# A change to a kernel

A Trainium2 kernel in raw Bass. Each change is traced through the code before it is run; then its result is given, and at the end why.

## The inputs

From the reference program:

~~~python
kernel_name = 'mk_adj_resnorm_d2_adj_r2_2effc1'
_drawn_inputs = setup_inputs
def setup_inputs(seed: int=0):
    np.random.seed(seed)
    _w = jnp.asarray
    def _rec_inputs():
        import jax
        import jax.numpy as jnp
        _gk = jax.random.key(seed)
        x = -0.000929 + 1 * jax.random.normal(jax.random.fold_in(_gk, 1), (8192, 64), jnp.float32)
        _w = (1.0 + jnp.arange(8192, dtype=jnp.float32)) ** (-0.5)
        _w = _w / _w.mean()
        _pij = jnp.clip(0.00195312 * _w[:, None] * _w[None, :], 0.0, 1.0)
        _a = jax.random.uniform(jax.random.fold_in(_gk, 2), (8192, 8192)) < _pij
        _a = jnp.logical_or(_a, jnp.eye(8192, dtype=bool))
        _af = _a.astype(jnp.float32)
        _af = _af * jax.random.uniform(jax.random.fold_in(_gk, 3), (8192, 8192), jnp.float32, 0.05, 1)
        adj = _af
        return (x, adj)
    x, adj = _rec_inputs()
    def _L0_gnn_setup():
        import jax, jax.numpy as jnp
        import numpy as np
        P_DROP = 0.1
        key = jax.random.key(seed)
        k1, k2, k3 = jax.random.split(key, 3)
        N, D = (8192, 64)
        x = jax.random.normal(k1, (N, D), dtype=jnp.float32)
        adj = jax.random.uniform(k2, (N, N), dtype=jnp.float32)
        u = jax.random.uniform(k3, (N, D), dtype=jnp.float32)
        return {'x': x, 'adj': adj, 'u': u}
    _L0_gnn_all = _L0_gnn_setup()
    _L0_gnn_in = {k: v for k, v in _L0_gnn_all.items() if k in ('u',)}
    del _L0_gnn_all
    def _L1_gnn_setup():
        import jax, jax.numpy as jnp
        import numpy as np
        N, D_IN, D_OUT = (8192, 64, 64)
        AVG_DEG = 32.0
        L2_EPS = 1e-12
        key = jax.random.key(seed)
        kx, ka, kw, kb = jax.random.split(key, 4)
        X = jax.random.normal(kx, (N, D_IN), dtype=jnp.float32)
        adj = (jax.random.uniform(ka, (N, N)) < AVG_DEG / N).astype(jnp.float32)
        bound = 1.0 / np.sqrt(2 * D_IN)
        W = jax.random.uniform(kw, (2 * D_IN, D_OUT), dtype=jnp.float32, minval=-bound, maxval=bound)
        b = jax.random.uniform(kb, (D_OUT,), dtype=jnp.float32, minval=-bound, maxval=bound)
        return {'X': X, 'adj': adj, 'W': W, 'b': b}
    _L1_gnn_all = _L1_gnn_setup()
    _L1_gnn_in = {k: v for k, v in _L1_gnn_all.items() if k in ('W', 'b')}
    del _L1_gnn_all
    return {'x': x, 'adj': adj, 'L0_gnn_u': _L0_gnn_in['u'], 'L1_gnn_W': _L1_gnn_in['W'], 'L1_gnn_b': _L1_gnn_in['b']}
def setup_inputs(seed=0):
    import zlib
    import numpy as np
    out = dict(_drawn_inputs(seed))
    spreads = {}
    factors = {'L1_gnn_b': 3.594}
    for name, (base, spread) in spreads.items():
        noise = np.random.default_rng([zlib.crc32(name.encode()), seed]).standard_normal(out[name].shape)
        drawn = base * np.exp(spread * noise) if base else spread * noise
        out[name] = jnp.asarray(drawn.astype(out[name].dtype))
    for name, factor in factors.items():
        out[name] = (out[name] * factor).astype(out[name].dtype)
    return out
~~~

## The kernel

This version passes the check below. Parts that the changes do not touch are left out, as marked.

~~~python
from collections import namedtuple
from contextlib import ExitStack
import concourse.bass as bass
from concourse import mybir
N, D, P = 8192, 64, 128
BLK = 512
TPB = BLK // P
NB = N // BLK
P_DROP = 0.1
LN_EPS = 1e-5
L2_EPS = 1e-12
SLOTS = 18
KEPT = 12
DEFER = 13
AHEAD = 8
EARLY = 1
RUN = 2
CHUNKS = 4
HEAD = 4
# ... lines 20 to 25 stand in the diff
    return i % 2
def up_halves(k, ev):
    return {"U": (0, 1, 0, 1), "L": (1 - low_half(k),) * TPB, "CU": (1,) * TPB}.get(ev[0], ())
Use = namedtuple("Use", "i j slot loads")
def keep_in_sbuf():
    def stay(i, j):
        return range(i, j + 1 if j < DEFER else NB)
    kept, live = set(), [0] * NB
    for i, j in sorted(((i, j) for i in range(NB) for j in range(i, NB)), key=lambda b: (len(stay(*b)), b)):
        if all(live[s] < KEPT for s in stay(i, j)):
            kept.add((i, j))
            for s in stay(i, j):
                live[s] += 1
    return kept
def spread(*lists):
    at = [((n - n % RUN + 0.5) / len(ls), m, x) for m, ls in enumerate(lists) for n, x in enumerate(ls)]
    return [x for _, _, x in sorted(at, key=lambda e: e[:2])]
def early_rows(k):
    return range(k + 1, k + 1 + EARLY_ROWS.get(k, 0))
def mix(one, two):
    at = [((n + 0.5) / len(ls), m, x) for m, ls in enumerate((one, two)) for n, x in enumerate(ls)]
    return [x for _, _, x in sorted(at, key=lambda e: e[:2])]
def step_events(k):
    if k == 0:
        return [("U", j) for j in range(NB)]
    kept = keep_in_sbuf()
    wide = [("U", j) for j in range(k, NB) if (k, j) not in kept]
    band = [("U", j) for j in range(k, NB) if (k, j) in kept]
# ... lines 54 to 56 left out
    if pairs and k % 2:
        pairs[0] = ("CU",) + pairs[0][1:] + ((band or wide).pop()[1],)
    free = spread(wide, low)
# ... lines 60 to 62 left out
    if early:
        return free[:HEAD] + mix(early, free[HEAD:] + hot[:1] + cold + hot[1:] + spread(band, [("L", k - 1)]))
    return head + hot[:1] + spread(rest, cold, hot[1:]) + spread(band, [("L", k - 1)])
def closing_order():
    return [NB // 2 - 2, NB // 2 - 1] + list(range(NB // 2 - 3, -1, -1))
def blocks_of(k, ev):
    if ev[0] in "UL":
        return [(k, ev[1])]
    if ev[0] == "E":
        return [(ev[1], ev[2])]
    rows = [i for i in (2 * ev[1], 2 * ev[1] + 1) if i <= ev[2]]
    return [(i, ev[2]) for i in rows] + ([(k, ev[3])] if ev[0] == "CU" else [])
def closing_groups(m):
    return [[(i, j) for i in (2 * m, 2 * m + 1) if i <= j] for j in range(max(DEFER, 2 * m), NB)]
def plan():
    kept = keep_in_sbuf()
    groups = [blocks_of(k, ev) for k in range(NB) for ev in step_events(k)]
    groups += [g for m in closing_order() for g in closing_groups(m)]
# ... lines 81 to 87 stand in the diff
            if b not in held:
                slot = min((s for s in range(SLOTS) if free_at[s] is not None and free_at[s] <= begin),
                           key=lambda s: (free_at[s], s))
                loads.append((b[0], b[1], slot, free_at[slot]))
                loads_in[slot] += 1
# ... lines 93 to 103 stand in the diff
    ACT = mybir.ActivationFunctionType
    AX = mybir.AxisListType
# ... lines 106 to 112 stand in the diff
    for k in range(NB):
        for ev in events[k]:
            n += len(blocks_of(k, ev))
            if ev[0] in ("C", "CU"):
                group_end.append(n)
            if ev[0] == "E":
                ahead_end.append(n)
            elif ev[0] != "C":
                end = n
        step_end.append(end)
    for m in order:
        n += sum(len(g) for g in closing_groups(m))
        group_end.append(n)
    with ExitStack() as ctx:
        def sb(name, shape):
            return ctx.enter_context(nc.sbuf_tensor(name, shape, fp32))
        def sem(name):
            return ctx.enter_context(nc.semaphore(name))
        adj_slots = sb("adj_slots", [P, SLOTS, TPB, BLK])
        feats = sb("feats", [P, N // P, 2 * D])
        agg2 = sb("agg2", [P, PAIRS, BLK])
        closing_operands = sb("closing_operands", [P, TPB, BLK])
        norm_scratch = sb("norm_scratch", [P, BLK])
        agg1 = sb("agg1", [P, BLK])
        stat = sb("stat", [P, 8, PT])
# ... lines 138 to 152 stand in the diff
                    for n, i in enumerate(sorted(ROWS_AHEAD))}
# ... lines 154 to 159 stand in the diff
        slot_loaded = [sem(f"slot_loaded{s}") for s in range(SLOTS)]
        xu_loaded = [sem(f"xu_loaded{c}") for c in range(CHUNKS)]
# ... lines 162 to 167 stand in the diff
        block_used = sem("block_used")
        up_out = sem("up_out")
        low_out = sem("low_out")
        ahead_out = sem("ahead_out")
        nat_done = sem("nat_done")
        nat_read = sem("nat_read")
        ln_var = sem("ln_var")
        ln_std = sem("ln_std")
        x1_ready = sem("x1_ready")
        col_out = sem("col_out")
        x1t_done = sem("x1t_done")
# ... lines 179 to 192 stand in the diff
        @block.sync
        def _(sp):
            def load_xu(c):
                part = slice(c * CT * D, (c + 1) * CT * D)
                sp.dma_start(x_stage[:, part], x[:, part]).then_inc(xu_loaded[c], 16)
                sp.dma_start(u_stage[:, part], u[:, part]).then_inc(xu_loaded[c], 16)
            load_xu(0)
            staged = True
            for n, (i, j, slot, used) in enumerate(loads):
                if staged and slot >= SLOTS - STAGE:
                    sp.wait_ge(xd_ready, 2 * CHUNKS)
                    staged = False
                if used:
                    sp.wait_ge(block_used, used)
# ... lines 207 to 237 stand in the diff
                tiles = slice(c * CT, (c + 1) * CT)
                part = slice(c * CT * D, (c + 1) * CT * D)
                act.wait_ge(masked, c + 1)
                nc.scalar.activation(feats[:, tiles, 0:D], u_stage[:, part].rearrange("p (t d) -> p t d", d=D),
                                     ACT.Copy, scale=1.0 / (1.0 - P_DROP)).then_inc(xd_ready, 1)
                nc.scalar.copy(feats[:, tiles, D:2 * D],
                               x_stage[:, part].rearrange("p (t d) -> p t d", d=D)).then_inc(xd_ready, 1)
            flushed = [0]
            begun = set()
            def keep_ahead(i):
                low = slice(low_half(i) * D, (low_half(i) + 1) * D)
                up = slice((1 - low_half(i)) * D, (2 - low_half(i)) * D)
                if i not in begun:
                    begun.add(i)
                    act.wait_ge(block_used, ahead_end[flushed[0]])
# ... lines 253 to 259 stand in the diff
                low = slice(low_half(k) * D, (low_half(k) + 1) * D)
                act.wait_ge(block_used, step_end[k])
                if k >= 1:
                    act.wait_ge(nat_done, k)
                if k in ROWS_AHEAD:
                    nc.scalar.copy(agg1[low, :], UP[k % 2][low, :]).then_inc(up_out, 1)
                else:
                    nc.scalar.copy(agg1[:, :], UP[k % 2]).then_inc(up_out, 2)
                    if k >= 1:
                        nc.scalar.copy(agg2[low, k // 2, :], LOW[k % 2]).then_inc(low_out, 1)
# ... lines 270 to 290 stand in the diff
            act.wait_ge(stored, 16 * PAIRS)
        @block.vector
        def _(dve):
            did = [0]
            def then(ins):
                did[0] += 1
                ins.then_inc(dve_did, 1)
                dve.wait_ge(dve_did, did[0])
            def wide(a, t):
                return a.unsqueeze(2).to_broadcast([P, t, D])
            def mask(c):
                part = slice(c * CT * D, (c + 1) * CT * D)
                dve.wait_ge(xu_loaded[c], 32)
                nc.vector.scalar_tensor_tensor(out=u_stage[:, part], in0=u_stage[:, part], scalar=P_DROP,
                                               in1=x_stage[:, part], op0=ALU.is_ge,
                                               op1=ALU.mult).then_inc(masked, 1)
# ... lines 307 to 321 stand in the diff
                                                    op0=ALU.mult, op1=ALU.add))
                then(nc.vector.tensor_tensor(sq, h, h, ALU.mult))
                then(nc.vector.tensor_reduce(total, sq, AX.X, ALU.add))
            def norm_rows(k):
                tiles = slice(k * TPB, (k + 1) * TPB)
                h = work
                agg = NAT.rearrange("p (t d) -> p t d", d=D)
                dve.wait_ge(nat_done, k + 1)
                dve.wait_ge(xd_ready, 2 * CHUNKS)
                if k >= 1:
                    dve.wait_ge(x1_ready, k)
                nc.vector.tensor_tensor(h, agg, feats[:, tiles, D:2 * D], ALU.add).then_inc(nat_read, 1)
                dve.wait_ge(nat_read, k + 1)
                then(nc.vector.memset(feats[:, tiles, D:D + 1], 1.0))
                centre_and_square(h, squares, stat[:, 0, 0:TPB], TPB)
                nc.vector.tensor_scalar(stat[:, 2, 0:TPB], stat[:, 0, 0:TPB], 1.0 / D, LN_EPS, ALU.mult,
                                        ALU.add).then_inc(ln_var, 1)
                dve.wait_ge(ln_std, k + 1)
                then(nc.vector.reciprocal(stat[:, 5, 0:TPB], stat[:, 3, 0:TPB]))
                then(nc.vector.tensor_tensor(lead[:, tiles], h[:, :, 0], stat[:, 5, 0:TPB], ALU.mult))
                nc.vector.tensor_tensor(feats[:, tiles, D + 1:2 * D], h[:, :, 1:D],
                                        stat[:, 5, 0:TPB].unsqueeze(2).to_broadcast([P, TPB, D - 1]),
                                        ALU.mult).then_inc(x1_ready, 1)
            def add_column(m, j):
# ... lines 346 to 348 left out
                dve.wait_ge(block_used, group_end[g])
                if row >= 1:
                    dve.wait_ge(low_out, row)
                else:
                    dve.wait_ge(consts_made, 1)
                if g:
                    dve.wait_ge(col_out, g)
                nc.vector.tensor_tensor(agg2[0:top, m, :], COL[g % 2][0:top, :], agg2[0:top, m, :],
                                        ALU.add).then_inc(col_out, 1)
# ... lines 358 to 360 left out
            def add_ahead(i):
                low = slice(low_half(i) * D, (low_half(i) + 1) * D)
                up = slice((1 - low_half(i)) * D, (2 - low_half(i)) * D)
                if i in begun:
                    dve.wait_ge(block_used, ahead_end[flushed[0]])
                    dve.wait_ge(ahead_out, 2 * flushed[0])
                    nc.vector.tensor_tensor(up_ahead[i], AHEAD_OUT[up, :], up_ahead[i],
                                            ALU.add).then_inc(ahead_out, 1)
                    nc.vector.tensor_tensor(agg2[low, i // 2, :], AHEAD_OUT[low, :], agg2[low, i // 2, :],
                                            ALU.add).then_inc(ahead_out, 1)
                begun.add(i)
                flushed[0] += 1
            def join_ahead(k):
                low = slice(low_half(k) * D, (low_half(k) + 1) * D)
                up = slice((1 - low_half(k)) * D, (2 - low_half(k)) * D)
                dve.wait_ge(block_used, step_end[k])
                dve.wait_ge(nat_done, k)
                dve.wait_ge(ahead_out, 2 * flushed[0])
                nc.vector.tensor_tensor(agg1[up, :], UP[k % 2][up, :], up_ahead[k], ALU.add).then_inc(up_out, 1)
                nc.vector.tensor_tensor(agg2[low, k // 2, :], LOW[k % 2], agg2[low, k // 2, :],
                                        ALU.add).then_inc(low_out, 1)
            mask(0)
            for k in range(NB):
                for e, ev in enumerate(events[k]):
                    if e == EARLY and k >= 1:
                        norm_rows(k - 1)
                    if ev[0] in ("C", "CU"):
                        add_column(ev[1], ev[2])
                    elif ev[0] == "E":
# ... lines 390 to 396 stand in the diff
            norm_rows(NB - 1)
# ... lines 398 to 423 stand in the diff
                nc.vector.scalar_tensor_tensor(out=rows_work, in0=wide(stat[:, 3, :], PT), scalar=-1.0 / D,
                                               in1=rows_work, op0=ALU.mult, op1=ALU.add).then_inc(centred, 1)
            def finish(q):
                dve.wait_ge(squared, q + 1)
                then(nc.vector.tensor_reduce(stat[:, 3, :], rows_squares, AX.X, ALU.add))
# ... lines 429 to 437 stand in the diff
            def close_columns(q):
                g, m = grouped[0], order[q]
                dve.wait_ge(block_used, group_end[g])
                dve.wait_ge(col_out, grouped_in_steps)
                dve.wait_ge(low_out, NB - 1)
                if q >= 2:
                    dve.wait_ge(z_done, q - 1)
                nc.vector.tensor_tensor(operands[q % 2][0:D, 0, :], COL[g % 2][0:D, :], agg2[0:D, m, :],
                                        ALU.add).then_inc(agg_ready, 1)
# ... lines 447 to 458 stand in the diff
        def _(pe):
            use = iter(uses)
            grouped = [0]
            ahead = [0]
            known = [0]
            def x1_known(j):
                if j >= known[0]:
                    known[0] = j + 1
                    pe.wait_ge(x1_ready, j + 1)
            def arrived(v):
                pe.wait_ge(slot_loaded[v.slot], 16 * v.loads)
                return adj_slots[:, v.slot]
            def up(k, v, halves, seen, todo):
                blk = arrived(v)
                if v.i == 0 and v.j % (NB // CHUNKS) == 0:
                    pe.wait_ge(xd_ready, 2 * (v.j // (NB // CHUNKS)) + 2)
                for t, h in enumerate(halves):
                    todo[h] -= 1
                    yield nc.tensor.matmul(UP[k % 2][h * D:(h + 1) * D, :], feats[:, v.j * TPB + t, 0:D],
                                           blk[:, t, :], start=not seen[h], stop=not todo[h])
# ... lines 479 to 484 stand in the diff
                                           blk[:, t, :], start=not seen[h], stop=last and t == TPB - 1)
                    seen[h] = True
            def turn_back(k):
                pe.wait_ge(up_out, 2 * (k + 1))
                if k >= 1:
                    pe.wait_ge(nat_read, k)
                else:
                    pe.wait_ge(consts_made, 1)
                for c in range(TPB):
                    for h in range(2):
                        nodes = slice(c * P + h * D, c * P + (h + 1) * D)
                        done = nc.tensor.matmul(NAT[h * D:(h + 1) * D, c * D:(c + 1) * D], agg1[:, nodes],
                                                ident_two[:, :], start=True, stop=True)
                done.then_inc(nat_done, 1)
            for k in range(NB):
                if k >= 3:
                    pe.wait_ge(low_out, k - 2)
# ... lines 502 to 507 left out
                lows, lows_todo = 0, TPB * sum(ev[0] == "L" for ev in events[k])
                for e, ev in enumerate(events[k]):
                    if e == EARLY and k >= 1:
                        turn_back(k - 1)
                    if ev[0] == "U":
                        for done in up(k, next(use), up_halves(k, ev), seen, todo):
                            pass
                        done.then_inc(block_used, 1)
                    elif ev[0] == "L":
                        v = next(use)
                        x1_known(v.j)
                        for t, _ in enumerate(up(k, v, up_halves(k, ev), seen, todo)):
                            done = nc.tensor.matmul(LOW[k % 2], feats[:, v.j * TPB + t, D:2 * D],
                                                    adj_slots[:, v.slot, t, :],
                                                    start=not lows, stop=lows == lows_todo - 1)
                            lows += 1
                        done.then_inc(block_used, 1)
                    elif ev[0] == "E":
# ... lines 526 to 531 left out
                        for t in range(TPB):
                            nc.tensor.matmul(AHEAD_OUT[(1 - low) * D:(2 - low) * D, :], feats[:, v.j * TPB + t, 0:D],
                                             blk[:, t, :], start=t == 0, stop=t == TPB - 1)
                            done = nc.tensor.matmul(AHEAD_OUT[low * D:(low + 1) * D, :],
                                                    feats[:, v.j * TPB + t, D:2 * D],
                                                    blk[:, t, :], start=t == 0, stop=t == TPB - 1)
                        done.then_inc(block_used, 1)
                        ahead[0] += 1
                    else:
                        g = grouped[0]
                        vs = [next(use) for _ in range(len(blocks_of(k, ev)))]
                        x1_known(ev[2])
                        if g >= 2:
                            pe.wait_ge(col_out, g - 1)
                        fresh = [False, False]
                        one = column(COL[g % 2], vs[0], fresh, True)
                        two = (up(k, vs[1], up_halves(k, ev), seen, todo) if ev[0] == "CU"
                               else column(COL[g % 2], vs[1], fresh, True))
                        for done_one, done in zip(one, two):
                            pass
                        done_one.then_inc(block_used, 1)
                        done.then_inc(block_used, 1)
                        grouped[0] += 1
# ... lines 555 to 591 stand in the diff
                turn_x1(q)
                g = grouped[0]
                if q >= 2:
                    pe.wait_ge(agg_ready, 2 * (q - 1))
                else:
                    pe.wait_ge(col_out, in_steps - 1 + q)
                fresh = [False, False]
                ended = 0
                for pair in closing_groups(m):
                    j = pair[0][1]
                    vs = [next(use) for _ in pair]
                    x1_known(j)
                    runs = [column(COL[g % 2], v, fresh, j == NB - 1) for v in vs]
                    for dones in zip(*runs):
# ... lines 606 to 619 stand in the diff
    import concourse.bacc as bacc
    from concourse.bass_utils import run_bass_kernel_spmd
    def by_tiles(a):
        return np.ascontiguousarray(np.asarray(a).reshape(N // P, P, D).transpose(1, 0, 2)).reshape(P, -1)
    nc = bacc.Bacc("TRN2", target_bir_lowering=False, num_devices=1)
    arrays = {
        "x": by_tiles(x),
        "adj": np.ascontiguousarray(
            np.asarray(adj).reshape(NB, BLK, NB, TPB, P).transpose(0, 2, 4, 3, 1)),
        "u": by_tiles(L0_gnn_u),
        "w": np.ascontiguousarray(L1_gnn_W),
        "b": np.ascontiguousarray(L1_gnn_b),
    }
    args = [nc.dram_tensor(f"in_{name}", a.shape, mybir.dt.float32, kind="ExternalInput").ap()
            for name, a in arrays.items()]
    out = nc.dram_tensor("out", (P, N // P * D), mybir.dt.float32, kind="ExternalOutput").ap()
    graph_layers_kernel(nc, *args, out)
    r = run_bass_kernel_spmd(nc, [{f"in_{name}": a for name, a in arrays.items()}], core_ids=[0])
    got = r.results[0]["out"]
    return np.ascontiguousarray(got.reshape(P, N // P, D).transpose(1, 0, 2)).reshape(N, D)
~~~

## The check

Each version is built for the chip and then run in the instruction-level simulator with its race detector on. The run must end, and the outputs must be finite and agree with the reference within bounds. A version can fail by a data race, a semaphore race, a deadlock, NaN or inf, wrong values, a read of memory that it has not written, or a refusal by the build. The simulator fills memory that was never written with NaN and refuses most reads of bytes that still belong to an earlier tile.

## Change 1, to the kernel above

~~~diff
--- before.py
+++ after.py
@@ -20,6 +20,8 @@
 EARLY_ROWS = {1: 8, 2: 7, 3: 4}
 STAGE = 4
 SHORT = 1
+SPREAD_BY_PE = (0, 5, 6, 7)
+W_STEP = 4
 XU_AFTER = (2, 4, 6)
 ROWS_AHEAD = {i for k in EARLY_ROWS for i in range(k + 1, k + 1 + EARLY_ROWS[k])}
 def low_half(i):
@@ -81,7 +83,7 @@
     order = [b for g in groups for b in g]
     last = {b: n for n, b in enumerate(order)}
     free_at, loads_in = [0] * SLOTS, [0] * SLOTS
-    held, uses, loads = {}, [], []
+    held, uses, loads, diag = {}, [], [], []
     for group in groups:
         begin = len(uses)
         for b in group:
@@ -93,11 +95,13 @@
                 free_at[slot] = None
                 held[b] = slot
             slot = held[b]
+            if b[0] == b[1] and len(diag) == b[0]:
+                diag.append((slot, len(uses) + 1))
             uses.append(Use(b[0], b[1], slot, loads_in[slot]))
         for n, b in enumerate(group):
             if begin + n == last[b] or b not in kept:
                 free_at[held.pop(b)] = begin + n + 1
-    return uses, loads
+    return uses, loads, diag
 def graph_layers_kernel(nc: bass.Bass, x: bass.AP, adj: bass.AP, u: bass.AP, w: bass.AP, b: bass.AP, out: bass.AP):
     fp32 = mybir.dt.float32
     ALU = mybir.AluOpType
@@ -106,7 +110,7 @@
     PAIRS = NB // 2
     PT = 2 * TPB
     CT = N // P // CHUNKS
-    uses, loads = plan()
+    uses, loads, diag = plan()
     events = [step_events(k) for k in range(NB)]
     order = closing_order()
     step_end, group_end, ahead_end, n = [], [], [], 0
@@ -138,15 +142,17 @@
         lead = sb("lead", [P, N // P])
         ident = sb("ident", [P, P])
         ident_two = sb("ident_two", [P, D])
-        w_par = sb("w_par", [P, 2, 2 * D + 1])
+        w_par = sb("w_par", [P, 2, D + 1])
+        pick = sb("pick", [P, 2, D])
         w_lead = sb("w_lead", [P, 2, D])
         psum = ctx.enter_context(nc.psum_tensor("psum", [P, 8, BLK], fp32))
         UP = [psum[:, 0, :], psum[:, 2, :]]
         LOW = [psum[h * D:(h + 1) * D, 1 + 2 * h, :] for h in range(2)]
         COL = [psum[:, 4, :], psum[:, 5, :]]
         NAT = psum[:, 6, 0:TPB * D]
-        DEG = psum[:, 6, TPB * D:TPB * D + PT]
-        X1T = psum[:, 7, :]
+        X1T = [psum[:, 7, :], psum[:, 1, :]]
+        Z_BANKS = [(0, 3), (2, 6)]
+        DEG = [psum[:, 0, :], psum[:, 2, :]]
         AHEAD_OUT = psum[:, 7, :]
         operands = [closing_operands[:, 0:2, :], closing_operands[:, 2:4, :]]
         up_ahead = {i: closing_operands[(1 - low_half(i)) * D:(2 - low_half(i)) * D, n // 2, :]
@@ -154,6 +160,7 @@
         work, squares = (norm_scratch[:, n * TPB * D:(n + 1) * TPB * D].rearrange("p (t d) -> p t d", d=D)
                          for n in range(2))
         rows_work, rows_squares = (feats[:, n * PT:(n + 1) * PT, 0:D] for n in range(2))
+        spread_deg = [norm_scratch, agg1]
         results = [agg2[:, m, :].rearrange("p (t d) -> p t d", d=D) for m in range(PAIRS)]
         x_stage = adj_slots[:, SLOTS - STAGE:SLOTS - STAGE // 2].rearrange("p s t n -> p (s t n)")
         u_stage = adj_slots[:, SLOTS - STAGE // 2:].rearrange("p s t n -> p (s t n)")
@@ -162,6 +169,9 @@
         w_loaded = sem("w_loaded")
         w_shifted = sem("w_shifted")
         bias_loaded = sem("bias_loaded")
+        diag_ready = sem("diag_ready")
+        deg_sent = sem("deg_sent")
+        deg_out = sem("deg_out")
         masked = sem("masked")
         xd_ready = sem("xd_ready")
         consts_made = sem("consts_made")
@@ -179,14 +189,16 @@
         x1t_out = sem("x1t_out")
         z_done = sem("z_done")
         z_read = sem("z_read")
-        deg_read = sem("deg_read")
         agg_ready = sem("agg_ready")
+        positive = sem("positive")
         sq_ready = sem("sq_ready")
         norm_ready = sem("norm_ready")
         centred = sem("centred")
         squared = sem("squared")
         result_ready = sem("result_ready")
         stored = sem("stored")
+        scaled = sem("scaled")
+        own_copied = sem("own_copied")
         made = sem("made")
         dve_did = sem("dve_did")
         block = ctx.enter_context(nc.Block())
@@ -207,31 +219,23 @@
                 sp.dma_start(adj_slots[:, slot], adj[i, j]).then_inc(slot_loaded[slot], 16)
                 if n in XU_AFTER:
                     load_xu(1 + XU_AFTER.index(n))
-                if n == 8:
-                    for par in range(2):
-                        own, agg = (1 - par) * D, par * D
-                        sp.wait_ge(consts_made, 1)
-                        sp.dma_start(w_par[agg:agg + D, par, 0:D], w[D:2 * D, :]).then_inc(w_loaded, 16)
-                        sp.dma_start(w_par[own:own + D, par, 0:D], w[D:2 * D, :]).then_inc(w_loaded, 16)
-                        sp.dma_start(w_par[own:own + D, par, D:2 * D], w[0:D, :]).then_inc(w_loaded, 16)
-                    sp.dma_start(w_lead[:, 0, :], w[D, :].partition_broadcast(P)).then_inc(w_loaded, 16)
-                    sp.dma_start(w_lead[:, 1, :], w[0, :].partition_broadcast(P)).then_inc(w_loaded, 16)
-                if n == 8 + NB:
-                    sp.wait_ge(w_shifted, 5)
-                    for par in range(2):
-                        own = (1 - par) * D
-                        sp.dma_start(w_par[own:own + 1, par, D:2 * D], b.unsqueeze(0)).then_inc(bias_loaded, 16)
         @block.gpsimd
         def _(pool):
             nc.gpsimd.memset(ident[:, :], 0.0).then_inc(made, 1)
             nc.gpsimd.memset(w_par[:, :, :], 0.0).then_inc(made, 1)
             nc.gpsimd.memset(agg2[0:D, 0, :], 0.0).then_inc(made, 1)
-            pool.wait_ge(made, 3)
+            nc.gpsimd.memset(pick[:, :, :], 0.0).then_inc(made, 1)
+            pool.wait_ge(made, 4)
             nc.gpsimd.affine_select(out=ident[:, :], in_=ident[:, :], compare_op=ALU.not_equal, fill=1.0,
                                     base=0, pattern=[[-1, P]], channel_multiplier=1).then_inc(made, 1)
-            pool.wait_ge(made, 4)
+            pool.wait_ge(made, 5)
             nc.gpsimd.tensor_tensor(ident_two[:, :], ident[:, 0:D], ident[:, D:2 * D],
                                     ALU.add).then_inc(consts_made, 1)
+            for slot, used in diag:
+                pool.wait_ge(block_used, used)
+                for t in range(TPB):
+                    square = adj_slots[:, slot, t, t * P:(t + 1) * P]
+                    nc.gpsimd.tensor_tensor(square, square, ident[:, :], ALU.add).then_inc(diag_ready, 1)
         @block.scalar
         def _(act):
             for c in range(CHUNKS):
@@ -253,7 +257,25 @@
                     nc.scalar.copy(up_ahead[i], AHEAD_OUT[up, :]).then_inc(ahead_out, 1)
                     nc.scalar.copy(agg2[low, i // 2, :], AHEAD_OUT[low, :]).then_inc(ahead_out, 1)
                 flushed[0] += 1
+            def load_weights():
+                act.wait_ge(consts_made, 1)
+                for par in range(2):
+                    agg = slice(par * D, (par + 1) * D)
+                    own = slice((1 - par) * D, (2 - par) * D)
+                    act.dma_start(w_par[agg, par, 0:D], w[D:2 * D, :]).then_inc(w_loaded, 16)
+                    act.dma_start(w_lead[agg, par, :], w[D, :].partition_broadcast(D)).then_inc(w_loaded, 16)
+                    act.dma_start(w_par[own, par, 0:D], w[0:D, :]).then_inc(w_loaded, 16)
+                    act.dma_start(w_lead[own, par, :], w[0, :].partition_broadcast(D)).then_inc(w_loaded, 16)
+            def load_bias():
+                act.wait_ge(w_shifted, 1)
+                for par in range(2):
+                    own = (1 - par) * D
+                    act.dma_start(w_par[own:own + 1, par, 0:D], b.unsqueeze(0)).then_inc(bias_loaded, 16)
             for k in range(NB):
+                if k == W_STEP:
+                    load_weights()
+                if k == W_STEP + 4:
+                    load_bias()
                 for ev in events[k]:
                     if ev[0] == "E":
                         keep_ahead(ev[1])
@@ -270,21 +292,48 @@
                 act.wait_ge(ln_var, k + 1)
                 nc.scalar.activation(stat[:, 3, 0:TPB], stat[:, 2, 0:TPB], ACT.Sqrt).then_inc(ln_std, 1)
             def finish(q):
+                first, second = Z_BANKS[q % 2]
+                z = psum[:, first:second + 1:second - first, 0:TPB * (D + 1)].rearrange("p r (c w) -> p r c w", w=D + 1)
+                act.wait_ge(z_done, q + 1)
+                nc.scalar.activation(rows_work.rearrange("p (r c) d -> p r c d", c=TPB), z[:, :, :, 0:D],
+                                     ACT.Relu).then_inc(positive, 1)
                 act.wait_ge(sq_ready, 2 * q + 1)
                 nc.scalar.activation(stat[:, 1, :], stat[:, 0, :], ACT.Sqrt).then_inc(norm_ready, 1)
                 act.wait_ge(centred, q + 1)
                 nc.scalar.activation(rows_squares, rows_work, ACT.Square).then_inc(squared, 1)
                 act.wait_ge(sq_ready, 2 * q + 2)
                 nc.scalar.activation(stat[:, 5, :], stat[:, 4, :], ACT.Sqrt).then_inc(norm_ready, 1)
-                act.wait_ge(result_ready, q + 1)
+                if q < PAIRS - 1:
+                    act.wait_ge(result_ready, q + 1)
+                    for t in range(PT):
+                        nc.scalar.activation(results[order[q]][:, t, :], rows_work[:, t, :], ACT.Copy,
+                                             scale=stat[:, 6, t:t + 1]).then_inc(scaled, 1)
+                    act.wait_ge(scaled, PT * (q + 1))
+                else:
+                    act.wait_ge(result_ready, q + 1)
                 act.dma_start(out[:, order[q] * PT * D:(order[q] + 1) * PT * D],
                               agg2[:, order[q], :]).then_inc(stored, 16)
-            for q, m in enumerate(order):
+            def send_degree(q):
+                act.wait_ge(agg_ready, 2 * q + 2)
+                if q >= 2:
+                    act.wait_ge(x1t_out, 2 * (q - 1))
+                for par in range(2):
+                    agg = par * D
+                    own = slice((1 - par) * D, (2 - par) * D)
+                    act.dma_start(spread_deg[q % 2][own, :],
+                                  operands[q % 2][agg:agg + 1, par, :].unsqueeze(1).to_broadcast([1, D, BLK])).then_inc(deg_sent, 16)
+            def copy_own(q):
                 act.wait_ge(x1t_done, q + 1)
                 if q >= 2:
                     act.wait_ge(z_done, q - 1)
-                nc.scalar.copy(operands[q % 2][D:2 * D, 0, :], X1T[D:2 * D, :]).then_inc(x1t_out, 1)
-                nc.scalar.copy(operands[q % 2][0:D, 1, :], X1T[0:D, :]).then_inc(x1t_out, 1)
+                for par in range(2):
+                    own = slice((1 - par) * D, (2 - par) * D)
+                    nc.scalar.copy(operands[q % 2][own, par, :], X1T[q % 2][own, :]).then_inc(own_copied, 1)
+            for q in range(PAIRS):
+                if q not in SPREAD_BY_PE:
+                    send_degree(q)
+                else:
+                    copy_own(q)
                 if q >= 1:
                     finish(q - 1)
             finish(PAIRS - 1)
@@ -307,15 +356,13 @@
             grouped = [0]
             def shift_weights():
                 dve.wait_ge(consts_made, 1)
-                for half in range(2):
-                    nc.vector.memset(w_par[half * D:half * D + 1, :, 2 * D:], 1.0).then_inc(w_shifted, 1)
+                for par in range(2):
+                    agg, own = par * D, (1 - par) * D
+                    then(nc.vector.memset(w_par[own:own + 1, par, D:], 1.0))
+                    then(nc.vector.memset(pick[agg:agg + 1, par, :], 1.0))
                 dve.wait_ge(w_loaded, 8 * 16)
-                lead2 = w_lead[:, 0, :].unsqueeze(1).to_broadcast([P, 2, D])
-                nc.vector.tensor_tensor(w_par[:, :, 0:D], w_par[:, :, 0:D], lead2, ALU.subtract).then_inc(w_shifted, 1)
-                for par in range(2):
-                    own = slice((1 - par) * D, (2 - par) * D)
-                    nc.vector.tensor_tensor(w_par[own, par, D:2 * D], w_par[own, par, D:2 * D], w_lead[own, 1, :],
-                                            ALU.subtract).then_inc(w_shifted, 1)
+                nc.vector.tensor_tensor(w_par[:, :, 0:D], w_par[:, :, 0:D], w_lead[:, :, :],
+                                        ALU.subtract).then_inc(w_shifted, 1)
             def centre_and_square(h, sq, total, t):
                 then(nc.vector.tensor_reduce(total, h, AX.X, ALU.add))
                 then(nc.vector.scalar_tensor_tensor(out=h, in0=wide(total, t), scalar=-1.0 / D, in1=h,
@@ -390,7 +437,7 @@
                         add_ahead(ev[1])
                     if k == 0 and e in XU_AFTER:
                         mask(1 + XU_AFTER.index(e))
-                if k == 0:
+                if k == W_STEP + 2:
                     shift_weights()
                 if k in ROWS_AHEAD:
                     join_ahead(k)
@@ -398,26 +445,21 @@
             def normalise(q):
                 m = order[q]
                 tiles = slice(m * PT, (m + 1) * PT)
-                z = psum[:, 2 * (q % 2):2 * (q % 2) + 2, :].rearrange("p r (c w) -> p (r c) w", w=2 * D)
+                first, second = Z_BANKS[q % 2]
+                z = psum[:, first:second + 1:second - first, 0:TPB * (D + 1)].rearrange("p r (c w) -> p r c w", w=D + 1)
                 own = feats[:, tiles, D + 1:2 * D]
+                floor = stat[:, 7, :].rearrange("p (r c) -> p r c", c=TPB)
                 dve.wait_ge(z_done, q + 1)
-                if q >= 1:
-                    dve.wait_ge(result_ready, q)
-                nc.vector.tensor_scalar(stat[:, 7, :], DEG, 1.0, None, ALU.max).then_inc(deg_read, 1)
-                dve.wait_ge(deg_read, q + 1)
-                then(nc.vector.reciprocal(stat[:, 7, :], stat[:, 7, :]))
-                then(nc.vector.tensor_tensor(rows_work, z[:, :, 0:D], wide(stat[:, 7, :], PT), ALU.mult))
-                nc.vector.tensor_tensor(rows_work, z[:, :, D:2 * D], rows_work, ALU.add).then_inc(z_read, 1)
-                dve.wait_ge(z_read, q + 1)
-                then(nc.vector.scalar_tensor_tensor(out=rows_squares, in0=rows_work, scalar=0.0,
-                                                    in1=rows_work, op0=ALU.max, op1=ALU.mult))
+                nc.vector.tensor_scalar(floor, z[:, :, :, D], L2_EPS, None, ALU.mult).then_inc(z_read, 1)
+                dve.wait_ge(positive, q + 1)
+                then(nc.vector.tensor_tensor(rows_squares, rows_work, rows_work, ALU.mult))
                 then(nc.vector.tensor_reduce(stat[:, 0, :], rows_squares, AX.X, ALU.add))
-                nc.vector.tensor_scalar(stat[:, 0, :], stat[:, 0, :], L2_EPS * L2_EPS, None,
-                                        ALU.max).then_inc(sq_ready, 1)
+                dve.wait_ge(z_read, 2 * q + 2)
+                then(nc.vector.tensor_tensor(stat[:, 7, :], stat[:, 7, :], stat[:, 7, :], ALU.mult))
+                nc.vector.tensor_tensor(stat[:, 0, :], stat[:, 0, :], stat[:, 7, :], ALU.max).then_inc(sq_ready, 1)
                 dve.wait_ge(norm_ready, 2 * q + 1)
                 then(nc.vector.reciprocal(stat[:, 2, :], stat[:, 1, :]))
-                then(nc.vector.scalar_tensor_tensor(out=rows_work, in0=rows_work, scalar=0.0,
-                                                    in1=wide(stat[:, 2, :], PT), op0=ALU.max, op1=ALU.mult))
+                then(nc.vector.tensor_tensor(rows_work, rows_work, wide(stat[:, 2, :], PT), ALU.mult))
                 then(nc.vector.tensor_tensor(rows_work[:, :, 0], rows_work[:, :, 0], lead[:, tiles], ALU.add))
                 then(nc.vector.tensor_tensor(rows_work[:, :, 1:D], rows_work[:, :, 1:D], own, ALU.add))
                 then(nc.vector.tensor_reduce(stat[:, 3, :], rows_work, AX.X, ALU.add))
@@ -429,9 +471,12 @@
                 nc.vector.tensor_scalar(stat[:, 4, :], stat[:, 3, :], 1.0 / D, LN_EPS, ALU.mult,
                                         ALU.add).then_inc(sq_ready, 1)
                 dve.wait_ge(norm_ready, 2 * q + 2)
-                then(nc.vector.reciprocal(stat[:, 6, :], stat[:, 5, :]))
-                nc.vector.tensor_tensor(results[order[q]], rows_work, wide(stat[:, 6, :], PT),
-                                        ALU.mult).then_inc(result_ready, 1)
+                if q < PAIRS - 1:
+                    nc.vector.reciprocal(stat[:, 6, :], stat[:, 5, :]).then_inc(result_ready, 1)
+                else:
+                    then(nc.vector.reciprocal(stat[:, 6, :], stat[:, 5, :]))
+                    nc.vector.tensor_tensor(results[order[q]], rows_work, wide(stat[:, 6, :], PT),
+                                            ALU.mult).then_inc(result_ready, 1)
             grouped_in_steps = grouped[0]
             dve.wait_ge(x1_ready, NB)
             dve.wait_ge(block_used, step_end[-1])
@@ -447,12 +492,34 @@
                 nc.vector.tensor_tensor(operands[q % 2][D:2 * D, 1, :], COL[g % 2][D:2 * D, :],
                                         agg2[D:2 * D, m, :], ALU.add).then_inc(agg_ready, 1)
                 grouped[0] += 1
+            def scale_own(q):
+                dve.wait_ge(x1t_done, q + 1)
+                if q in SPREAD_BY_PE:
+                    dve.wait_ge(deg_out, 1 + SPREAD_BY_PE.index(q))
+                    dve.wait_ge(own_copied, 2 + 2 * SPREAD_BY_PE.index(q))
+                    deg, x1t = DEG[q % 2], [operands[q % 2][(1 - par) * D:(2 - par) * D, par, :] for par in range(2)]
+                else:
+                    dve.wait_ge(deg_sent, 32 * sum(p not in SPREAD_BY_PE for p in range(q + 1)))
+                    deg, x1t = spread_deg[q % 2], [X1T[q % 2][(1 - par) * D:(2 - par) * D, :] for par in range(2)]
+                for par in range(2):
+                    own = slice((1 - par) * D, (2 - par) * D)
+                    nc.vector.scalar_tensor_tensor(out=operands[q % 2][own, par, :], in0=deg[own, :], scalar=1.0,
+                                                   in1=x1t[par], op0=ALU.max,
+                                                   op1=ALU.mult).then_inc(x1t_out, 1)
             for q in range(PAIRS):
-                if q >= 1:
+                if q - 1 in SPREAD_BY_PE and q - 1 > 0:
                     normalise(q - 1)
-                close_columns(q)
-                if q >= 1:
+                    close_columns(q)
                     finish(q - 1)
+                    scale_own(q)
+                elif q >= 1:
+                    close_columns(q)
+                    normalise(q - 1)
+                    scale_own(q)
+                    finish(q - 1)
+                else:
+                    close_columns(q)
+                    scale_own(q)
             normalise(PAIRS - 1)
             finish(PAIRS - 1)
         @block.tensor
@@ -479,6 +546,8 @@
                     seen[h] = True
             def column(bank, v, seen, last):
                 blk = arrived(v)
+                if v.i == v.j:
+                    pe.wait_ge(diag_ready, TPB * (v.i + 1))
                 h = v.i % 2
                 for t in range(TPB):
                     yield nc.tensor.matmul(bank[h * D:(h + 1) * D, :], feats[:, v.j * TPB + t, D:2 * D],
@@ -555,37 +624,46 @@
             def turn_x1(q):
                 m = order[q]
                 x1_known(2 * m + 1)
-                if q >= 1:
-                    pe.wait_ge(x1t_out, 2 * q)
+                if q == 1:
+                    pe.wait_ge(low_out, NB - 1)
+                elif q >= 2:
+                    pe.wait_ge(x1t_out, 2 * (q - 1))
                 for c in range(TPB):
                     for par in range(2):
                         half = (1 - par) * D
-                        done = nc.tensor.matmul(X1T[half:half + D, c * P:(c + 1) * P],
+                        done = nc.tensor.matmul(X1T[q % 2][half:half + D, c * P:(c + 1) * P],
                                                 feats[:, (2 * m + par) * TPB + c, D:2 * D], ident[:, :],
                                                 start=True, stop=True)
                 done.then_inc(x1t_done, 1)
+            def spread_degree(q):
+                pe.wait_ge(agg_ready, 2 * q + 2)
+                if q >= 2:
+                    pe.wait_ge(z_read, 2 * (q - 1))
+                    pe.wait_ge(positive, q - 1)
+                for par in range(2):
+                    own = slice((1 - par) * D, (2 - par) * D)
+                    done = nc.tensor.matmul(DEG[q % 2][own, :], pick[:, par, :], operands[q % 2][:, par, :],
+                                            start=True, stop=True)
+                done.then_inc(deg_out, 1)
             def times_w(q):
                 pe.wait_ge(agg_ready, 2 * q + 2)
                 pe.wait_ge(x1t_out, 2 * q + 2)
-                if q >= 2:
-                    pe.wait_ge(z_read, q - 1)
-                if q >= 1:
-                    pe.wait_ge(deg_read, q)
-                else:
+                if q == 1:
                     pe.wait_ge(nat_read, NB)
+                elif q >= 2:
+                    pe.wait_ge(z_read, 2 * (q - 1))
+                    pe.wait_ge(positive, q - 1)
                 for par in range(2):
                     for c in range(TPB):
                         for h in range(2):
                             nodes = slice(c * P + h * D, c * P + (h + 1) * D)
-                            nc.tensor.matmul(psum[h * D:(h + 1) * D, 2 * (q % 2) + par, c * P:(c + 1) * P],
-                                                    operands[q % 2][:, par, nodes],
-                                                    w_par[:, par, 0:2 * D], start=True, stop=True)
-                            done = nc.tensor.matmul(DEG[h * D:(h + 1) * D, par * TPB + c:par * TPB + c + 1],
-                                                    operands[q % 2][:, par, nodes],
-                                                    w_par[:, par, 2 * D:], start=True, stop=True)
+                            done = nc.tensor.matmul(psum[h * D:(h + 1) * D, Z_BANKS[q % 2][par],
+                                                         c * (D + 1):(c + 1) * (D + 1)],
+                                                    operands[q % 2][:, par, nodes], w_par[:, par, :],
+                                                    start=True, stop=True)
                 done.then_inc(z_done, 1)
             pe.wait_ge(ahead_out, 2 * ahead[0])
-            pe.wait_ge(w_shifted, 5)
+            pe.wait_ge(w_shifted, 1)
             pe.wait_ge(bias_loaded, 2 * 16)
             in_steps = grouped[0]
             for q, m in enumerate(order):
@@ -606,14 +684,18 @@
                         pass
                     for done in dones:
                         done.then_inc(block_used, 1)
-                    due = 1 if q == SHORT else 2
-                    if ended < due <= ended + len(pair):
-                        if q == 0:
-                            turn_back(NB - 1)
-                        else:
+                    ended += 1
+                    if q == 0 and ended == 1:
+                        turn_back(NB - 1)
+                    if q - 1 in SPREAD_BY_PE:
+                        if ended == 1:
+                            spread_degree(q - 1)
+                        elif ended == 2:
                             times_w(q - 1)
-                    ended += len(pair)
+                if q >= 1 and q - 1 not in SPREAD_BY_PE:
+                    times_w(q - 1)
                 grouped[0] += 1
+            spread_degree(PAIRS - 1)
             times_w(PAIRS - 1)
 def kernel(x, adj, L0_gnn_u, L1_gnn_W, L1_gnn_b):
     import numpy as np
~~~

### Trace

1. The diff in order.
- Constants: `SPREAD_BY_PE = (0, 5, 6, 7)`, `W_STEP = 4`.
- `plan()`: also returns `diag`, a (slot, block_used count) pair per diagonal block.
- Tensors: `w_par` shrinks to [P, 2, 65]; `pick` [P, 2, 64] is new; `X1T` takes banks 7 and 1, z takes (0, 3) and (2, 6), `DEG` takes 0 and 2; `spread_deg` aliases `norm_scratch` and `agg1`.
- Semaphores: `diag_ready`, `deg_sent`, `deg_out`, `positive`, `scaled`, `own_copied` are added; `deg_read` goes.
- SP: the weight loads leave its queue.
- Pool: fourth memset, then an identity added to each diagonal block.
- ACT: weight and bias DMAs, Relu of z, scaling of results, `send_degree`, `copy_own`.
- DVE: `shift_weights`, `normalise`, `finish`, `scale_own`, a new closing order.
- PE: `diag_ready` wait, `turn_x1`, `spread_degree`, `times_w`, a new schedule inside the closing groups.

2. Diagonal blocks. Could one be evicted between Pool's add and its column use? `stay(i, i)` has length 1 for i < 13 and for i = 15, 3 for i = 13, 2 for i = 14. Short stays are taken first. At step 15 the blocks with length at most 3 are (15,15), (14,14), (14,15), (13,13), (13,14), (13,15): six, under `KEPT` = 12. All diagonals are kept and stay held until `last[b]`. The add waits `block_used` >= `used`, counted past the first (U) use. The column use waits `diag_ready` >= 4*(i+1). The slot is reloaded only after the column use's `block_used`. Both sides are ordered.

3. Pool setup: four memsets give `made` = 4, `affine_select` gives 5, and `ident_two` gives `consts_made`. The waits 4 and 5 match. GpSimd touches SBUF only, as the Trainium skill's PSUM page requires.

4. Weights. Eight DMAs give `w_loaded` = 128, and DVE waits 8*16. ACT issues them at k = 4 and DVE shifts at k = 6. ACT loads the bias at k = 8 behind `w_shifted` >= 1, which the single subtract gives. PE waits 1 and 32. The memset of column D and of `pick` is completed through `dve_did` before the subtract, so PE's wait covers them. This closes.

5. Arithmetic. Is the self loop still there? Formerly own rows also met w[D:2*D]; now the identity in the diagonal block puts own features and 1 into the aggregate and the degree. Own rows are multiplied by max(deg, 1) and z column D is max(deg, 1). The floor becomes (1e-12 * deg) squared, about 1e-24 or more, a normal fp32. L2 normalisation removes the common factor. The formula holds.

6. Spread by DMA, q = 1 to 4. The source is [1, 64, 512] and the destination [64, 512]; element counts agree, 32768 each. Whether the builder takes the differing ranks is not shown. `agg1` at q = 1: `send_degree(1)` waits `agg_ready` >= 4, which needs `block_used` from PE groups after `turn_back(15)`, so its reads are over. q = 3 waits `x1t_out` >= 4, after `scale_own(1)`. `deg_sent` thresholds 32, 64, 96, 128 match two DMAs each.

7. PSUM banks at the closing. `turn_x1(1)` writes bank 1 after `low_out` >= 15. `spread_degree(0)` writes bank 0 after `up_out` >= 32 in `turn_back(15)`. `times_w(0)` writes banks 0 and 3 after `x1t_out` >= 2, hence after `scale_own(0)` has read `DEG[0]`. `times_w(1)` writes banks 2 and 6 after `nat_read` >= 16. No collision found here.

8. First closing trips. PE q = 0, m = 6: groups j = 13, 14, 15, with `turn_back(15)` after the first. DVE: `close_columns(0)` gives `agg_ready` = 2, then `scale_own(0)` waits `x1t_done` 1, `deg_out` 1, `own_copied` 2. PE q = 1, m = 7 has two groups: `spread_degree(0)` after the first gives `deg_out` = 1; `times_w(0)` after the second gives `z_done` = 1 once `x1t_out` = 2. ACT runs `copy_own(0)`, giving `own_copied` = 2. No cycle so far.

9. DVE q = 1. `q - 1 > 0` is false, so `close_columns(1)`, `normalise(0)`, `scale_own(1)`, `finish(0)`. ACT runs `send_degree(1)` behind `agg_ready` 4, then `finish(0)`: `z_done` 1 holds, and Relu gives `positive` = 1.

10. Inside `normalise(0)`: does every wait have its increments?
- `dve.wait_ge(z_done, q + 1)`: 1, met.
- `nc.vector.tensor_scalar(floor, z[:, :, :, D], L2_EPS, None, ALU.mult).then_inc(z_read, 1)`: `z_read` becomes 1.
- `dve.wait_ge(positive, q + 1)`: 1, met; then the square and the reduce.
- `dve.wait_ge(z_read, 2 * q + 2)`: needs 2.

Who gives the second? The ACT Relu increments `positive`, not `z_read`. The old addition carrying `.then_inc(z_read, 1)` is removed. The matmuls increment `z_done`, `deg_out`, `x1t_done`, `nat_done` or `block_used`. The unprinted ranges lie in `step_events`, `add_column` and PE's step loop, all unchanged. The passing version used `dve.wait_ge(z_read, q + 1)` with one increment per pair, so those ranges supply no such increment in the closing. `z_read` stays at 1.

11. Could a later instruction supply it? The next `z_read` increment is in `normalise(1)`, behind this wait on the same DVE queue. PE proceeds: q = 2 runs its groups, but `times_w(1)` waits `x1t_out` >= 4, needing `scale_own(1)`, which sits behind the stuck wait. ACT's `finish(0)` waits `sq_ready` >= 1, which DVE gives only after the stuck wait. All three engines stop. PE's `z_read` thresholds of `2 * (q - 1)` assume the same two increments per pair, so the mismatch is not confined to one line.

12. Remaining places. In `finish`, `scaled` reaches 8 per pair and ACT waits `PT * (q + 1)`, which agrees. `own_copied` thresholds 2, 4, 6, 8 agree with q = 0, 5, 6, 7. The strided bank slices 0:4:3 and 2:7:4 select (0, 3) and (2, 6); four runs of 65 columns are 260 fp32, inside one 512-word bank.

13. Weighing. The DMA rank difference is only a possible build refusal. The `z_read` wait of 2 against one increment is certain on every schedule, and no earlier race was found. The forecast is a hang at the first pair's `normalise`.

Verdict before the run: it deadlocks (chance of passing: 3 in 100).

### Result

The version failed with a data race.

~~~text
RaceCondition: Single-core race (core 0)
READ(closing_operands) without proper synchronization with prior op WRITE(closing_operands) which is Activation instruction #74, but this READ is only synchronized with Activation instructions through #73.
Prior Instruction I-932 : ACT TensorCopy wait:S[x1t_done]>=1 out=[dt.float32@closing_operands_set+131072:[[2048, 64], [1, 512]]] in=[dt.float32@psum_set+265728:[[4096, 64], [1, 512]]]  update:S[own_copied]++1
Current Instruction I-4622 :  PE Matmult wait:S[agg_ready]>=2 out=[dt.float32@psum_set+262144:[[4096, 64], [1, 512]]] in=[dt.float32@closing_operands_set:[[2048, 128], [1, 512]], dt.float32@pick_set:[[128, 128], [1, 64]]] start_tensor_calc=True stop_tensor_calc=True tile_size=(128, 64) tile_position=(0, 64) 
~~~

## Trying a fix

The message pairs an ACT copy with a PE matmul. The copy, with `x1t_done` >= 1, writes `closing_operands` from element 131072 = 64 * 2048, so partitions 64 to 127 of column 0: `copy_own(0)`, `par` = 0. The matmul waits `agg_ready` >= 2 and reads all 128 partitions against `pick`: `spread_degree(0)`. `agg_ready` orders only DVE's aggregate halves, and the copy's `own_copied` is waited on by DVE alone. Zero rows of `pick` do not stop PE from reading the own half. The change's new `spread_degree` lacks that wait, for q = 0, 5, 6 and 7 alike. PE must wait `own_copied` >= 2, 4, 6, 8, before `DEG` is formed; one line there covers all four. Separately, step 10's count still holds: `z_read` gains 1 per pair where every threshold assumes 2, so its producer must add 2.

~~~diff
--- before.py
+++ after.py
@@ -451,5 +451,5 @@
                 floor = stat[:, 7, :].rearrange("p (r c) -> p r c", c=TPB)
                 dve.wait_ge(z_done, q + 1)
-                nc.vector.tensor_scalar(floor, z[:, :, :, D], L2_EPS, None, ALU.mult).then_inc(z_read, 1)
+                nc.vector.tensor_scalar(floor, z[:, :, :, D], L2_EPS, None, ALU.mult).then_inc(z_read, 2)
                 dve.wait_ge(positive, q + 1)
                 then(nc.vector.tensor_tensor(rows_squares, rows_work, rows_work, ALU.mult))
@@ -637,4 +637,5 @@
                 done.then_inc(x1t_done, 1)
             def spread_degree(q):
+                pe.wait_ge(own_copied, 2 + 2 * SPREAD_BY_PE.index(q))
                 pe.wait_ge(agg_ready, 2 * q + 2)
                 if q >= 2:
~~~

PE now reads both halves after ACT's two copies. ACT reaches `copy_own(q)` without needing `spread_degree(q)`, so no cycle arises; later copies increment after the counted ones on the same queue. Two counts per pair satisfy `2 * q + 2` on DVE and `2 * (q - 1)` on PE, and `up_out` already takes an increment of 2. The closing phase beyond the first pair has not run, so a further race or a wrong value there is the main risk. Chance of passing: 82 in 100.

The patched version failed with a data race.

~~~text
PsumBankConflict: PSUM bank conflict (core 0): Activation READ(psum) and the earlier DVE READ(psum) both use PSUM bank 0, partitions 0-31, and nothing orders them: the earlier instruction is DVE instruction #263 and engine Activation is only synchronized with DVE instructions through #262. Two engines may not access one 2048-byte PSUM bank within the same 32-partition quadrant at the same time, reads included and whether or not their bytes overlap (here partitions 0-127 on DVE and 0-127 on Activation): the bank is one single-ported RAM per partition and the hardware does not arbitrate. On trn2 the NEFF runs to completion and NRT reports TRAINIUM_NC_ERROR_TYPE_PSUM_COLLISION (NRT_EXEC_COMPLETED_WITH_ERR, code 1004), a colliding read can return corrupted data and a colliding Activation or DVE write is mostly dropped; measured for every pairing of a PE write, an Activation read or write and a DVE read or write in one block, clean across quadrants and across banks. Order the two with a semaphore wait, or put them on different banks. (neuron-cc's scheduler fences such pairs, in a pass con
~~~

### A second try, on top of the first

The `closing_operands` race is gone; another fault of the change, which it hid, now shows. The message, cut at its end, has ACT reading PSUM bank 0 on partitions 0 to 127 with DVE instruction #263 unordered before it; ACT knows DVE through #262 only. `Z_BANKS[0]` is (0, 3). ACT's Relu in `finish(q)` waits `z_done` only, and DVE's `floor` read of column D in `normalise(q)` waits the same, so both enter the two z banks together. Different columns do not help: the Trainium skill's PSUM page counts read against read on one bank and quadrant as a collision. Formerly DVE alone read z. ACT must wait until `floor` is done: `z_read` >= `2 * q + 2`, with 2 counts per pair. DVE waits `positive` only afterwards. One line covers all eight pairs.

~~~diff
--- before.py
+++ after.py
@@ -296,4 +296,5 @@
                 z = psum[:, first:second + 1:second - first, 0:TPB * (D + 1)].rearrange("p r (c w) -> p r c w", w=D + 1)
                 act.wait_ge(z_done, q + 1)
+                act.wait_ge(z_read, 2 * q + 2)
                 nc.scalar.activation(rows_work.rearrange("p (r c) d -> p r c d", c=TPB), z[:, :, :, 0:D],
                                      ACT.Relu).then_inc(positive, 1)
~~~

DVE's `floor` needs only `z_done`, and `z_read` rises before DVE waits `positive`, so the new wait closes no cycle: ACT has issued `copy_own` or `send_degree` of the next pair before it reaches `finish`. The other closing reads of ACT and DVE, of `X1T` and `DEG`, are on different banks or ordered through PE. Later pairs, the DMA spread and the final values are still unseen, which keeps some risk. Chance of passing: 86 in 100.

The patched version passed the check.

The run confirms that both reported conflicts are gone and that the closing phase ends with agreeing values; it was not run on a chip. This cures both. The `z_read` increment of 2 was tested only with the other lines. "its producer must add 2" is false: lowering the thresholds also serves. "ACT must wait until `floor` is done" is also false: DVE could read `floor` behind `positive`.

## Why change 1 failed

A wait on a semaphore orders only the accesses that come before the increments it counts. Before the change PE read the closing operands in `times_w` alone, behind `x1t_out`, which ACT's own copies incremented.

The second rule is the Trainium skill's PSUM page: two engines may not be in one bank and quadrant together, reads included. A shared `z_done` wait starts both readers and does not order one against the other. By the second message, this pair can end a run on trn2 with status 1004 and return corrupted data.

On a chip (not run) the reported pair is likely harmless. `pick` is 0 on the own rows, so a finite old or new value adds zero; only stale NaN or inf would spoil the degree. The bytes held `up_ahead` or earlier closing data, likely finite.

The trace in hindsight. Step 8 put `copy_own(0)` and `spread_degree(0)` side by side but tested them only for a cycle. The `:` in `operands[q % 2][:, par, :]`, against `own` in `copy_own`, showed a second writer with no PE wait. Step 13's "no earlier race was found" rests on that gap.

Steps 10 and 11 hold on the printed lines. The hang lies behind the race, so the first run did not reach it, and the first try mended it together with the race; no run showed it.

Step 7 ordered PE's writes against earlier readers, and its "No collision found here" left out two readers of one z bank. Step 9 had ACT's Relu start at `z_done`, and step 10 had DVE's `tensor_scalar` start there too. The second run reported that pair. The patched version makes ACT wait `z_read` first.

To carry over. When a matmul reads all partitions of an operand whose halves have different writers, find for each writer a wait that orders the read after it, directly or through another engine, even where the other operand is zero on those rows. When a change gives a PSUM bank a second reading engine, order the two readers as well wherever they share a 32-partition quadrant, or put them on different banks. Then compare when each fault is reached before ranking a certain hang first.
